# A change to a kernel

A Trainium2 kernel in Tile. Each change is traced through the code before it is run; then its result is given, and at the end why.

## The inputs

From the reference program:

~~~python
kernel_name = 'mk_metaformer_d2_conv_nchw256_4e8ece'
~~~

The reference program's inputs, by name, type and shape:

~~~text
x: float32 [2, 256, 64, 64]
L0_conv_w_qk: float32 [512, 256]
L0_conv_qk_g: float32 [512]
L0_conv_qk_b: float32 [512]
L0_conv_qk_m: float32 [512]
L0_conv_qk_v: float32 [512]
L0_conv_w_v: float32 [256, 256]
L0_conv_v_g: float32 [256]
L0_conv_v_b: float32 [256]
L0_conv_v_m: float32 [256]
L0_conv_v_v: float32 [256]
L0_conv_w_pe: float32 [256, 1, 5, 5]
L0_conv_pe_g: float32 [256]
L0_conv_pe_b: float32 [256]
L0_conv_pe_m: float32 [256]
L0_conv_pe_v: float32 [256]
L0_conv_w_proj: float32 [256, 256]
L0_conv_pr_g: float32 [256]
L0_conv_pr_b: float32 [256]
L0_conv_pr_m: float32 [256]
L0_conv_pr_v: float32 [256]
L0_ffn_U_i: float32 [256, 256]
L0_ffn_V_i: float32 [256, 256]
L0_ffn_b_i: float32 [256]
L0_ffn_U_f: float32 [256, 256]
L0_ffn_V_f: float32 [256, 256]
L0_ffn_b_f: float32 [256]
L0_ffn_U_c: float32 [256, 256]
L0_ffn_V_c: float32 [256, 256]
L0_ffn_b_c: float32 [256]
L0_ffn_U_o: float32 [256, 256]
L0_ffn_V_o: float32 [256, 256]
L0_ffn_b_o: float32 [256]
L1_conv_w_hw: float32 [32, 1, 3, 3]
L1_conv_b_hw: float32 [32]
L1_conv_w_w: float32 [32, 1, 1, 11]
L1_conv_b_w: float32 [32]
L1_conv_w_h: float32 [32, 1, 11, 1]
L1_conv_b_h: float32 [32]
L1_conv_ln_g: float32 [32]
L1_conv_ln_b: float32 [32]
L1_conv_in_proj_w: float32 [128, 32]
L1_conv_conv1d_w: float32 [64, 1, 4]
L1_conv_conv1d_b: float32 [64]
L1_conv_x_proj_w: float32 [34, 64]
L1_conv_dt_proj_w: float32 [64, 2]
L1_conv_dt_proj_b: float32 [64]
L1_conv_A_log: float32 [64, 16]
L1_conv_D: float32 [64]
L1_conv_out_proj_w: float32 [32, 64]
L1_ffn_gate_w: float32 [256, 8]
L1_ffn_gate_b: float32 [8]
L1_ffn_W1: float32 [8, 256, 512]
L1_ffn_b1: float32 [8, 512]
L1_ffn_W2: float32 [8, 512, 256]
L1_ffn_b2: float32 [8, 256]
~~~

## The kernel

This version passes the check below. Parts that the changes do not touch are left out, as marked.

~~~python
from contextlib import ExitStack
import numpy as np
import concourse.bass as bass
import concourse.tile as tile
from concourse import mybir
from concourse.bass import ds
from concourse.masks import make_identity
F32 = mybir.dt.float32
BF16 = mybir.dt.bfloat16
I32 = mybir.dt.int32
AF = mybir.ActivationFunctionType
ALU = mybir.AluOpType
AX = mybir.AxisListType
PSUM = bass.MemoryType.PSUM
P = 128
B, C, HH, WW = 2, 256, 64, 64
N = HH * WW
HEADS, HD, AREA = 8, 32, 4
NA = N // AREA
AROWS = HH // AREA
CH = 64
STEPS = N // CH
WARM = 14
# ... lines 24 to 26 left out
E, HID = 8, 512
TB, RB = 512, 256
# ... lines 29 to 38 left out
def window(d, size, lo=0, hi=None):
    hi = size if hi is None else hi
    return max(0, -(lo + d)), min(size, hi - lo - d)
class Shared:
    def __init__(self, tc, ctx, ap):
        nc = tc.nc
        cp = ctx.enter_context(tc.tile_pool(name="shared", bufs=1))
# ... lines 46 to 58 left out
        at = COL[name].start + i
# ... lines 60 to 70 left out
def area_attention(tc, sh, ap):
    nc, x = tc.nc, sh.x
    NM, NQ, GH = NA // P, NA // 512, HEADS // 2
    AREAS = [(b, a) for b in range(B) for a in range(AREA)]
    FULL, HALVES = slice(0, NA), [slice(512 * h, 512 * h + 512) for h in range(NQ)]
    with ExitStack() as ctx:
        cp = ctx.enter_context(tc.tile_pool(name="a_const", bufs=1))
        p1 = ctx.enter_context(tc.tile_pool(name="a_1", bufs=1))
# ... lines 79 to 81 left out
        ps2 = ctx.enter_context(tc.tile_pool(name="a_psum_2", bufs=1, space=PSUM))
        ctx.enter_context(tc.manual_schedule())
        for i, (b, a) in enumerate(AREAS):
# ... lines 85 to 88 left out
        for name in ("wq", "wk", "wv", "wpr"):
# ... lines 90 to 92 left out
        ones = cp.tile([P, HD], F32, name="ones")
        nc.gpsimd.memset(ones, 1.0)
# ... lines 95 to 98 left out
        held, xns, vhs, vts, qs, ks, kds, mxs, accs, ys, nms = ({} for _ in range(11))
        GROUPS = [(A, c) for A in range(len(AREAS)) for c in range(2)]
        HM = NM // NQ
# ... lines 102 to 107 left out
        def wide():
            return ps1.tile([P, 2, 512], F32, name="ps", tag="ps")
        def bank():
            return ps2.tile([P, 512], F32, name="po", tag="po")
        def temp(name, A):
            if (name, A) not in held:
                if early[0] is not None and A == 0:
# ... lines 115 to 118 left out
        def columns_of(half, part):
            return HALVES[half] if part is None else slice(512 * half + 256 * part, 512 * half + 256 * part + 256)
# ... lines 121 to 125 left out
        def area(A):
            b, a = AREAS[A]
            return x[:, :, b, a * NA : (a + 1) * NA]
        def average(src, to, half, more=None):
            ps = bank()
            for c in range(len(src)):
                nc.tensor.matmul(
                    ps, sh.mean_w, src[c][:, HALVES[half]], start=c == 0, stop=c == len(src) - 1
                )
            if more is None:
                nc.scalar.copy(to[:, HALVES[half]], ps)
            else:
                nc.scalar.activation(to[:, HALVES[half]], ps, AF.Identity, bias=more)
        def mean(A, half):
            average([area(A)[:, c] for c in range(2)], temp("pm", A), half)
        def mean_sum(A):
            mark(nc.vector.tensor_tensor(temp("pm", A), area(A)[:, 0], area(A)[:, 1], ALU.add))
# ... lines 143 to 148 left out
        def centre(A, c, at=FULL):
            if A not in xns:
                xns[A] = p1.tile([P, 2, NA], F32, name="xn")
            mark(nc.vector.tensor_tensor(xns[A][:, c, at], area(A)[:, c, at], temp("pm", A)[:, at], ALU.subtract))
        def square(A, c, at=FULL):
# ... lines 154 to 156 left out
        def root(A, part, at=FULL):
            n = (at.stop - at.start) // 32
            if part == 0:
# ... lines 160 to 163 left out
            elif part == 3:
                y = held.pop(("root", at.start))
# ... lines 166 to 169 left out
            else:
                cut = slice((part - 1) * n // 2, part * n // 2)
                y, t = held["root", at.start][:, cut], held["turned", at.start][:, cut]
                nc.gpsimd.tensor_tensor(y, t, minus_half.to_broadcast([P, n // 2]), ALU.pow)
        def scale(A, c, at=FULL):
# ... lines 175 to 177 left out
        def v_half(A, c, half):
            if A not in vhs:
                vhs[A] = p2.tile([P, 2, AROWS + 4, WW], F32, name="vh")
            ps, r0 = bank(), 2 + half * AROWS // NQ
            project(w["wv"], c, columns(xns[A]), HALVES[half], ps)
# ... lines 183 to 189 left out
        def v_tokens(A, c, half):
            blocks = bank().rearrange("p (m d) -> p m d", d=P)
            src = vhs[A][:, c, 2 : 2 + AROWS].rearrange("p r w -> p (r w)")
            if half == 0:
                vts[A, c] = p2.tile([P, NM, P], F32, name="vt")
# ... lines 195 to 198 left out
        def rows_of(wt, G, half, s, t, out, ps, part):
            A, c = GROUPS[G]
            ps = bank() if ps is None else ps
            at = columns_of(half, part)
# ... lines 203 to 205 left out
        def query(G, half, part=None, ps=None):
            if not part:
                if half == 0:
                    nms[G] = p2.tile([P, NQ, GH, NM], F32, name="nm")
                qs[G, half] = p2.tile([P, 512], F32, name=f"q{half}")
            rows_of(w["wq"], G, half, s_qk, t_qk, qs[G, half], ps, part)
        def key(G, half, ps=None):
# ... lines 213 to 220 left out
        CHUNKS += [(i, n) for i in range(HM, NM) for n in range(NQ)]
        def maxima(G, at):
            i, n = CHUNKS[at] if G == 0 else divmod(at, 2)
            keys = ks[G, n] if G == 0 else ks[G, 0] if n else kds[G]
            tiles, made = [wide(), wide()], []
            for h in range(GH):
                made.append(nc.tensor.matmul(
# ... lines 228 to 239 left out
            else:
                for h in range(GH):
# ... lines 242 to 246 left out
            return made[1].ins
        def join(G, half, eng=nc.gpsimd):
            nm = nms[G][:, :, :, HM * half : HM * half + HM]
            rest = p1.tile([P, GH, HM], F32, name="rest")
            parts = held["parts"] = p1.tile([P, GH, 3, HM], BF16, name="parts")
            least = nm[:, 0]
            if G == 0:
                nc.vector.tensor_tensor(rest, nm[:, 0], nm[:, 1], ALU.min)
                least = rest
            for i in range(2):
                eng.tensor_copy(parts[:, :, i], least)
                eng.tensor_tensor(rest if i == 0 else parts[:, :, 2], least, parts[:, :, i], ALU.subtract)
                least = rest
        def place(G, half):
            n = GH * 3 * HM
            ps = bank()[:n, :P]
            nc.tensor.matmul(
                ps, held.pop("parts").rearrange("p h k i -> p (h k i)"), ident_b, start=True, stop=True
            )
            rows = p1.tile([n, P], BF16, name="rows")
            nc.scalar.copy(rows, ps)
            mxs[G, half] = p1.tile([P, 512], BF16, name=f"mx{half}")
            for h in range(GH):
                nc.sync.dma_start(
                    mxs[G, half][HD * h : HD * h + 3].rearrange("k (i n) -> k i n", n=P),
                    rows[3 * HM * h : 3 * HM * (h + 1)],
                )
        def taps(A):
            vh, a = vhs[A], AREAS[A][1]
            for lower in range(2):
                for c in range(2):
# ... lines 278 to 283 left out
                    for k in range(25):
# ... lines 285 to 289 left out
                        part = accs[A, c][:, r0:r1, w0:w1]
                        mark(nc.vector.scalar_tensor_tensor(
                            part, vh[:, c, 2 + r0 + dy : 2 + r1 + dy, w0 + dx : w1 + dx],
                            w_pe[:, c, k : k + 1], part, ALU.mult, ALU.add,
                        ))
                        yield
# ... lines 296 to 304 stand in the diff
            to = area(A)[:, co]
            nc.scalar.activation(to, to, AF.Identity, bias=t_pr[:, co : co + 1])
        def scores(G, n, m):
            tiles, k = [wide(), wide()], ks[G, m // HM]
            for h in range(GH):
                at = slice(HD * h, HD * h + 3)
# ... lines 311 to 314 left out
            for h in range(GH):
# ... lines 316 to 319 left out
            exs = []
            for i in range(2):
                exs.append(pe.tile([P, 2, 512], F32, name=f"{'ex' if m % 4 else 'sx'}{i}", bufs=2))
                nc.scalar.activation(exs[i], tiles[i], AF.Exp, scale=HD**-0.5)
            return exs
        values_of = [None]
        def on_columns(to, h, lhs, exs, first, last):
            nc.tensor.matmul(
                to[head(h)], lhs, exs[h // 2][:, h % 2], start=first, stop=last, tile_position=(0, HD * h)
            )
        def values(G, n, m, exs):
            A, c = GROUPS[G]
            if m == 0:
                values_of[0] = ps2.tile([P, 512], F32, name="av_o")
            for h in range(GH):
                on_columns(values_of[0], h, vts[A, c][:, m, head(h)], exs, m == 0, m == NM - 1)
            if m == NM - 1:
# ... lines 337 to 346 stand in the diff
            nc.vector.reciprocal(small, turned.rearrange("p (k i) -> p k i", i=32)[:, :, 0])
            nc.vector.transpose(
                total.rearrange("p (k i) -> p k i", i=32), small.unsqueeze(2).to_broadcast([P, 512 // 32, 32])
            )
            mark(nc.vector.tensor_tensor(y, y, total, ALU.mult))
        with ExitStack() as own:
# ... lines 353 to 359 left out
            s_pr, t_pr = fold("pr", 2)
# ... lines 361 to 377 left out
            first, second = (norm(at, half) for half, at in enumerate(HALVES))
            next(first)
            next(first)
# ... lines 381 to 383 left out
            for _ in first:
                pass
            query(0, 0, None, wide()[:, 0])
            key(0, 0, wide()[:, 0])
# ... lines 388 to 394 left out
            for _ in second:
# ... lines 396 to 398 left out
            key(0, 1, wide()[:, 0])
# ... lines 400 to 409 left out
            place(0, 0)
# ... lines 411 to 417 left out
        BEFORE = {2: [(0, place, 1)], 14: [(1, place, 0)]}
        BEFORE_AREA = [{4: [(1, square_sum)], 10: [(1, scale, 1)]}, {}]
        BEHIND = [
# ... lines 421 to 426 left out
        BEHIND_AREA = [
            {
                0: [(1, mean_of_sum, 1)], 1: [(-1, shift, 0)], 3: [(0, v_tokens, 0, 1)],
                4: [(1, variance_of_sum, 0)], 5: [(1, variance_of_sum, 1), (-1, shift, 1)], 6: [(0, v_tokens, 1, 0)],
                7: [(-1, output, 0, 0)], 8: [(-1, output, 1, 0, 0)], 9: [(-1, output, 0, 1)],
                12: [(-1, output, 1, 0, 1)], 14: [(0, v_tokens, 1, 1)],
            },
            {
                1: [(1, v_half, 0, 0)], 3: [(1, v_half, 1, 0), (2, mean_sum)], 5: [(-1, output, 1, 1)],
# ... lines 436 to 439 left out
        LATE = {11: [(1, join, 0)], 15: [(2, key_difference), (1, join, 1)]}
        LATE_AREA = [
            {
                1: [(1, centre, 0), (1, centre, 1)], 2: [(1, square, 0)], 3: [(1, square, 1)],
                4: [(-1, add_taps, 1)], 5: [(1, root, 0)], 6: [(1, root, 1)], 7: [(1, root, 2)],
                9: [(1, root, 3), (1, scale, 0)],
            },
            {15: [(0, add_taps, 0)]},
        ]
        BEFORE_FIRST = {0: [(1, query, 1)], 5: [(0, place, 1)], 14: [(1, place, 0)]}
        BEHIND_FIRST = {**BEHIND[0], 0: [(1, key, 1)], 1: []}
        BEHIND_AREA_FIRST = {**BEHIND_AREA[0], 0: []}
        LATE_FIRST = {0: [(1, key_difference)], 3: [(0, join, 1)], **LATE}
        AHEAD = {t: [(1, t)] for t in range(16)}
        order = [(0, 8 + i) for i in range(8)] + [(1, i) for i in range(16)]
        AHEAD_FIRST = dict(AHEAD)
        for t in range(16):
            AHEAD_FIRST[t] = [order.pop(0) for _ in range(2 if t < 8 else 1)]
        TAPS = [
# ... lines 459 to 464 stand in the diff
        ]
        def works(G, t, *tables):
            A, c = GROUPS[G]
            mine, around = tables
            plan = [(f, G + k, a, len(GROUPS)) for k, f, *a in mine.get(t, ())]
            plan += [(f, A + k, a, len(AREAS)) for k, f, *a in around.get(t, ())]
            for f, at, a, end in plan:
                if 0 <= at < end:
                    f(at, *a)
        at_end = mybir.DependencyInfo(mybir.DependencyClass.Sync, mybir.DependencyReason.DATA)
        pending, due, total = None, {}, None
        conv = iter(())
        for g in range(16 * len(GROUPS)):
            G, t = divmod(g, 16)
            A, c = GROUPS[G]
            n, m = divmod(t, NM)
# ... lines 481 to 493 stand in the diff
                if G + k < len(GROUPS):
                    mm = maxima(G + k, at)
            if m == 0:
# ... lines 497 to 543 stand in the diff
    nc.vector.tensor_scalar(f, v, eps, None, ALU.add)
    nc.vector.tensor_scalar(a, f, -0.5, None, ALU.mult)
    nc.vector.tensor_scalar(i, f.bitcast(I32), 1, None, ALU.logical_shift_right)
    nc.vector.tensor_copy(f, i)
    nc.vector.tensor_scalar(f, f, -1.0, float(0x5F3759DF), ALU.mult, ALU.add)
    nc.vector.tensor_copy(i, f)
    y = i.bitcast(F32)
    yield y
    for _ in range(3):
# ... lines 553 to 557 left out
def three_parts(nc, pool, rest, name):
# ... lines 559 to 561 left out
    part = pool.tile(shape, BF16, name=f"{name}_part")
    for i in range(3):
        nc.vector.tensor_copy(part, rest)
        nc.vector.tensor_copy(parts[32 * i : 32 * i + 1], part[32 * i : 32 * i + 1])
        if i < 2:
            nc.vector.tensor_tensor(rest, rest, part, ALU.subtract)
    return parts
def recurrence(tc, sh, ap, mx, chunks):
    nc, x, tok = tc.nc, sh.x, sh.tok
    xn, xrows = mx.xn, mx.xrows
    M, K = B * CH, 4
    AFTER, EARLY = STEPS - 16, 4
    with ExitStack() as ctx:
        cp = ctx.enter_context(tc.tile_pool(name="r_const", bufs=1))
# ... lines 576 to 582 left out
        def halve():
            for k in range(2):
                for c in range(2):
                    nc.vector.tensor_scalar(v[:, k, c], v[:, k, c], 0.5, None, ALU.mult)
# ... lines 587 to 595 left out
        def normalise(tag, steps, again):
            with ExitStack() as own:
# ... lines 598 to 635 left out
                ready, last = measure(raw.pop(0)), None
                for g, j in enumerate(steps):
                    if g + 2 < len(steps):
                        raw[g + 2] = turn(steps[g + 2])
                    now, ready = ready, measure(raw.pop(g + 1)) if g + 1 < len(steps) else None
                    back = scale(*now)
                    if last is not None:
                        nc.scalar.copy(*last)
                    last = xs[:, :, j : j + K].rearrange("p c k m -> p c (k m)"), back.rearrange("p c k m -> p c (k m)")
                nc.scalar.copy(*last)
# ... lines 646 to 649 left out
        def run(pool, ps, m, xin, h, hc, houts, beside=None, ahead=None, kept=None, onward=None):
            late = len(houts) - (WARM if kept is not None else 0)
            def begin(j):
                banks = [ps.tile([P, 4, P], F32, name=f"z{c}") for c in range(2)]
                z = [[t[:, g, :m] for g in range(3)] for t in banks]
                if j >= late:
                    apart = beside.bank()
                    held = kept(j - late).rearrange("p c (g m) -> p c g m", g=3)
                    for c in range(2):
                        z[c][1] = apart[:, c, :m]
# ... lines 660 to 662 left out
                    nc.tensor.matmul(
                        apart[:, :, :m], sh.ident, held[:, :, 1], start=True, stop=False, skip_group_check=True
# ... lines 665 to 674 left out
            def gates(now, c, t=None, some=tuple(reversed(GATES))):
                t = pool.tile([P, 3, m], F32, name=f"t{c}") if t is None else t
                for g in some:
# ... lines 678 to 681 left out
            def next_cell(t, c):
                cell = pool.tile([P, m], F32, name=f"cell{c}")
                nc.vector.scalar_tensor_tensor(cell, t[:, 0], 1.0, t[:, 2], ALU.add, ALU.mult)
                if hc is not None:
# ... lines 686 to 694 left out
            def shift(a):
                return a.rearrange("p (b s) -> p b s", b=B)[:, :, : CH - 1]
            z, banks = begin(0)
            for j, out in enumerate(houts):
# ... lines 699 to 703 left out
                for c, g, k in order if h is not None else ():
# ... lines 705 to 708 left out
                turned = beside.turn(j - 1) if beside is not None and j else None
                if ahead is not None and ahead.main:
# ... lines 711 to 713 left out
                if ahead is not None and not ahead.main:
# ... lines 715 to 726 left out
                else:
                    parts = []
                    for c in range(2):
# ... lines 730 to 733 left out
                        if onward is None or j + 1 < len(houts):
                            two_states(out[:, c], hc_new[:, c], *parts[c])
                        else:
                            two_states(*(a[:, c, :, 1:] for a in onward[0]), *(shift(a) for a in parts[c]))
                    if onward is not None and j + 1 == len(houts):
                        for c in range(2):
                            two_states(*(a[:, c] for a in onward[1]), *parts[c])
                if turned is not None:
                    beside.add(j - 1, turned)
                    beside.tick(j > 56, j >= late)
                if ahead is not None:
                    ahead.after(j, here, banks)
                h, hc = out, hc_new
            if beside is not None:
                beside.add(len(houts) - 1, beside.turn(len(houts) - 1))
            return h, hc
        class Ahead:
            def __init__(self, xp, ps):
# ... lines 752 to 756 left out
                self.main, self.kept = False, {}
            def bank(self):
                return self.ps.tile([P, 2, C], F32, name="two", tag="two")
            def head(self, made):
                self.made = made
                self.pairs = [*range(STEPS - WARM, STEPS, 2), *range(AFTER, STEPS - WARM, 2)]
                dummy = made.tile([P, 1], F32, name="dummy")
                self.minus_half = made.tile([P, 1], F32, name="minus_half")
                nc.gpsimd.memset(self.minus_half, -0.5)
                nc.scalar.activation(dummy, sh.eps5, AF.Sqrt)
                self.take(0)
                self.measure(0)
                self.take(1)
                for i, eng, to in ((0, nc.vector, self.raw(-1)), (1, nc.gpsimd, self.raw(1))):
                    at = self.steps(i)
                    inv, less = self.inv[:, at], self.less[:, at]
                    if i == 1:
                        self.measure(1)
                    nc.scalar.activation(inv, self.mv[:, at, 1], AF.Sqrt, bias=sh.eps5)
                    nc.vector.reciprocal(inv, inv)
                    nc.vector.scalar_tensor_tensor(less, self.mv[:, at, 0], -1.0, inv, ALU.mult, ALU.mult)
                    self.head_scale(eng, i, to)
# ... lines 779 to 785 stand in the diff
                self.pool_root(self.steps(i))
                self.head_scale(nc.gpsimd, i, self.raw(i))
            def pool_root(self, at):
                inv, less = self.inv[:, at], self.less[:, at]
                nc.gpsimd.tensor_scalar(inv, self.mv[:, at, 1], 1e-5, None, ALU.add)
                nc.gpsimd.tensor_tensor(inv, inv, self.minus_half.to_broadcast([P, at.stop - at.start]), ALU.pow)
# ... lines 792 to 795 left out
            def take(self, i):
                self.turn_head(i)
                self.keep_head(i)
            def turn_head(self, i):
                self.taken = self.bank()
# ... lines 801 to 816 left out
            def head_back(self, i, xt):
                two = self.bank().rearrange("p a (b m) -> p a b m", b=2)
# ... lines 819 to 821 left out
            def back(self, j):
                if self.main:
# ... lines 824 to 829 left out
                for j0 in range(4 * (j - 1), 4 * j, 2) if 0 < j <= AFTER // 4 else ():
                    two = self.bank()
# ... lines 832 to 836 left out
            def turn_back(self, q):
                two = self.bank().rearrange("p c k -> p (c k)")[:, :C].rearrange("p (c m) -> p c m", c=2)
                back_step(two, self.xt.pop(q))
                self.back_at = q, two
            def keep_u(self, i, z):
                held = xs[:, 1, 4 + 6 * (i % 4) : 10 + 6 * (i % 4)].rearrange("p a m -> p (a m)")
                held = held.rearrange("p (c n) -> p c n", c=2)
                for c in range(2):
                    nc.scalar.copy(held[:, c], z[c][:, 0:3].rearrange("p g m -> p (g m)"))
                nc.sync.dma_start(mx.u_rows[i], held)
            def fetch_u(self, i):
                held = xs[:, :, 3 * i : 3 * i + 3].rearrange("p c a m -> p c (a m)")
# ... lines 849 to 854 stand in the diff
                    self.keep_u(j + 1, z)
                if self.main and 30 <= j < 30 + WARM:
                    self.fetch_u(j - 30)
                if not self.main and j + 2 < len(self.pairs):
                    self.keep_head(j + 2)
                    self.measure(j + 2)
                    self.head_root(j + 2)
                if not self.main:
                    self.measure_turned()
                if not self.main and j + 1 < len(self.pairs):
                    self.head_back(j + 1, self.raw(j + 1))
                if not self.main and j == 7:
                    mx.prepare(self.made, self.bank()[:, 0, : B * DI])
                if self.main and EARLY <= j + 2 < AFTER or not self.main and j >= WARM - EARLY:
                    q, two = self.back_at
                    nc.scalar.copy(xs[:, :, q], two)
                if self.main:
# ... lines 872 to 903 left out
        class Beside:
# ... lines 905 to 907 left out
            def bank(self):
                return self.ps.tile([P, 2, C], F32, name="two", tag="two")
            def turn(self, j):
                turned = self.bank()[:, 0]
# ... lines 912 to 914 left out
            def add(self, j, turned):
# ... lines 916 to 921 left out
                if j + 1 in self.ends:
                    by_pool = self.minus_half is not None and STEPS - WARM <= j < STEPS - 1
                    self.roots.append((self.pool_root if by_pool else self.root)(self.start, j + 1, self.mv))
                    self.start = j + 1
            def pool_root(self, j0, j1, mv):
                n, part = j1 - j0, slice(j0, j1)
# ... lines 928 to 930 left out
                nc.gpsimd.tensor_tensor(mx.less[:, part], mv[:, :n, 0], inv[:, :n], ALU.mult)
                nc.gpsimd.tensor_scalar(mx.less[:, part], mx.less[:, part], -1.0, None, ALU.mult)
                nc.gpsimd.tensor_scalar(mx.more[:, part], inv[:, :n], 1.0, None, ALU.add)
                self.norms += [(j0 + i, inv[:, i : i + 1]) for i in range(n)]
                yield
            def root(self, j0, j1, mv):
                n, part = j1 - j0, slice(j0, j1)
# ... lines 938 to 940 left out
                else:
                    y = self.pool.tile([P, n], F32, name="last")
# ... lines 943 to 946 left out
                nc.vector.scalar_tensor_tensor(mx.less[:, part], mv[:, :n, 0], -1.0, y, ALU.mult, ALU.mult)
                nc.vector.tensor_scalar(mx.more[:, part], y, 1.0, None, ALU.add)
                self.norms += [(j0 + i, inv[:, i : i + 1]) for i in range(n)]
                yield
            def norm(self):
                w, inv = self.norms.pop(0)
# ... lines 953 to 956 left out
            def add_norm(self, by_pool=False):
                w = self.left.pop(0)
# ... lines 959 to 963 left out
            def half_stats(self):
                while self.rest_of:
                    w = self.rest_of.pop(0)
                    nc.vector.bn_stats(mx.half[:, w, 0], tok[:, w, :P])
            def step(self):
                if self.roots and next(self.roots[0], self) is self:
                    self.roots.pop(0)
            def tick(self, fast=False, by_pool=False):
                if self.left:
                    self.add_norm(by_pool)
                for _ in range(1 + fast):
# ... lines 975 to 985 left out
        if chunks:
            made = ctx.enter_context(tc.tile_pool(name="r_made", bufs=1))
            mx.begin()
            sp = ctx.enter_context(tc.tile_pool(name="r_step", bufs=2))
# ... lines 990 to 993 left out
            first = cp.tile([P, 2, 2, M], F32, name="first")
            nc.gpsimd.memset(first, 0.0)
            ahead.head(made)
            guess, one = mx.guess, mx.one
            nc.gpsimd.memset(one, 1.0)
            tail = [xs[:, :, j] for j in range(STEPS - WARM, STEPS)]
            outs = [lambda: sp.tile([P, 2, M], F32, name="hw")] * WARM
            ways = (
                [first[:, i].rearrange("p c (b s) -> p c b s", b=B) for i in range(2)],
                [guess[:, i] for i in range(2)],
            )
            run(sp, ps, M, tail, None, None, outs, None, ahead, None, ways)
            ahead.main = True
# ... lines 1007 to 1010 left out
            h, hc = run(sp, ps, M, steps, first[:, 0], first[:, 1], steps, beside, ahead, ahead.kept.get)
            beside.rest()
            for i, t in enumerate((h, hc)):
                nc.vector.tensor_tensor(guess[:, i], guess[:, i], t, ALU.subtract)
            for b in range(B):
                last = slice(CH * (b + 1) - 1, CH * (b + 1))
                nc.gpsimd.memset(guess[:, :, :, last], 0.0)
            return beside.left
        mx.begin()
        with ExitStack() as own:
            made = own.enter_context(tc.tile_pool(name="r_made2", bufs=1))
            pc = own.enter_context(tc.tile_pool(name="r_psum_made", bufs=1, space=PSUM))
            own.enter_context(tc.manual_schedule())
            mx.prepare(made, pc.tile([P, 512], F32, name="made")[:, : B * DI])
            nc.gpsimd.memset(xn[:, :, 0:1], 0.0)
            nc.gpsimd.memset(xn[:, :, WW + 1 :], 0.0)
            halve()
        normalise("2", range(0, STEPS, K), True)
        load_tokens()
        with ExitStack() as own:
            wp = own.enter_context(tc.tile_pool(name="r_seq", bufs=1))
            sp = own.enter_context(tc.tile_pool(name="r_seq_step", bufs=2))
# ... lines 1033 to 1055 left out
def states_off(tc, guess, one, flag, ps):
# ... lines 1057 to 1065 left out
    total = ps.tile([P, 512], F32, name="total", tag="m")
    nc.tensor.matmul(total[0:1, 0:1], good, one[:, 0:1], start=True, stop=True)
    yield
    nc.vector.tensor_scalar(flag, total[0:1, 0:1], float(off.shape[1] * P), None, ALU.is_lt)
    yield
class Mixers:
    def __init__(self, tc, ctx, sh, ap, half, xrows):
# ... lines 1073 to 1075 left out
        cp = ctx.enter_context(tc.tile_pool(name="m_const", bufs=1))
# ... lines 1077 to 1085 left out
        self.half = half
# ... lines 1087 to 1097 left out
        self.ones = cp.tile([96, P], BF16, name="m_ones")
# ... lines 1099 to 1106 left out
        at = 4 * B * DI
# ... lines 1108 to 1114 left out
    def prepare(self, tp, both):
# ... lines 1116 to 1122 left out
        nc.tensor.matmul(both, *self.parts, start=True, stop=True)
        nc.vector.tensor_copy(self.w_dt, both)
# ... lines 1125 to 1133 left out
        nc.gpsimd.memset(self.ones, 1.0)
# ... lines 1135 to 1137 left out
    def add_norm(self, eng, w):
        part = self.sh.tok[:, w, :P]
        eng.tensor_scalar(part, part, self.more[:, w : w + 1], self.less[:, w : w + 1], ALU.mult, ALU.add)
    def convolutions(self, pool, ps):
        nc, xn, tok = self.tc.nc, self.xn, self.sh.tok
        def bank(name):
            return ps().tile([P, 512], F32, name=name, tag="m")
        def begin(at, n):
            pc = bank("pc").rearrange("p (c w) -> p c w", w=WW)[:, :n]
            bias = self.b_conv[:, at : at + n].unsqueeze(2).to_broadcast([96, n, WW])
            nc.tensor.matmul(pc, self.ones, bias, start=True, stop=False, skip_group_check=True)
# ... lines 1149 to 1170 left out
        def turn(at):
            pt = bank("pt").rearrange("p (i m) -> p i m", m=P)
# ... lines 1173 to 1198 left out
        bands = [at for at, _ in pieces if at is not None]
        ready = [fetch(*bands.pop(0))]
        for at, work in pieces:
            w = ready.pop(0) if at is not None else None
            if not ready and bands:
                ready.append(fetch(*bands.pop(0)))
# ... lines 1205 to 1208 left out
    def centre(self, pool, lo, hi, wide):
# ... lines 1210 to 1216 left out
        wide.tensor_tensor(halves, halves, m.unsqueeze(3).to_broadcast(all_), ALU.subtract)
        sq = pool.tile(all_, F32, name=f"c_sq{n}")
        if wide is nc.gpsimd:
            wide.tensor_tensor(sq, halves, halves, ALU.mult)
# ... lines 1221 to 1224 left out
        if wide is nc.gpsimd:
            nc.vector.tensor_scalar(v, v, 1.0 / GC, None, ALU.mult)
            *_, v = root_steps(nc, pool, v, few, 1e-5)
# ... lines 1228 to 1231 left out
        wide.tensor_tensor(halves, halves, v.unsqueeze(3).to_broadcast(all_), ALU.mult)
        yield
    def run(self, left, check=None):
# ... lines 1235 to 1238 left out
        with ExitStack() as ctx:
            p1 = ctx.enter_context(tc.tile_pool(name="m_1", bufs=1))
# ... lines 1241 to 1246 left out
            def bank(name):
                return psum[0].tile([P, 512], F32, name=name, tag="m")
            def temp(name):
                tag = "wm" if name == "rows" and temps[-1] is pt else name
# ... lines 1251 to 1254 left out
            def before_line(now, before):
                xl = now["xl"] = p2.tile([P, 4 + ML], F32, name="xl")
                if before is None:
# ... lines 1258 to 1261 left out
            def line(now, i):
                now["line"] = []
                for h in range(2):
                    part = bank("part")
                    now["line"].append(part)
                    for c in range(4):
                        at = CN * i + 4 * h + c
                        for half in range(2):
                            for b in range(B):
                                r = slice(64 * b, 64 * b + 64)
                                to = part[GC * b : GC * (b + 1), c * P : (c + 1) * P]
# ... lines 1273 to 1278 left out
            def line_out(now, apart):
                g, b_ = (sh.col(n, 0, 0, BC) for n in ("ln_g", "ln_b"))
                for h, part in enumerate(now.pop("line")):
                    for up in range(2):
                        to = now["xl"][BC * up : BC * (up + 1), 3 + up + 512 * h : 3 + up + 512 * (h + 1)]
                        if apart and up:
                            nc.vector.tensor_scalar(to, part[:BC], g, b_, ALU.mult, ALU.add)
                        else:
                            nc.scalar.activation(to, part[:BC], AF.Identity, scale=g, bias=b_)
            def gate(now, at):
                pz = now["pz", at.start] = bank("pz")
                to = slice(3 + at.start, 3 + at.stop)
                nc.tensor.matmul(pz, self.w_in[:BC, BD : 2 * BD], now["xl"][:BC, to], start=True, stop=True)
            def gate_out(now):
                zs = now["zs"] = p1.tile([P, ML], F32, name="zs")
                each_half(lambda at: nc.scalar.activation(zs[:, at], now.pop(("pz", at.start)), AF.Silu))
            def inner(now, at):
                pu = now["pu", at.start] = bank("pu")
# ... lines 1297 to 1299 left out
            def inner_out(now):
                u = now["u"] = p1.tile([P, ML], F32, name="u")
                each_half(
                    lambda at: nc.scalar.activation(u[:, at], now.pop(("pu", at.start)), AF.Silu, bias=sh.col("c1_b"))
                )
            def b_and_c(now, at):
                pbc = now["pbc", at.start] = bank("pbc")
# ... lines 1307 to 1322 left out
            def step_sizes(now, at):
                pd = now["pd", at.start] = bank("pd")
                nc.tensor.matmul(pd, self.w_dt, now["u"][:, at], start=True, stop=True)
            def absolute(now):
                e, _ = now["e"], now["top"] = temp("e"), temp("top")
# ... lines 1328 to 1330 left out
            def positive(now, at, apart):
                pd = now.pop(("pd", at.start))
                if apart:
# ... lines 1334 to 1351 left out
            def whole(now, eng):
# ... lines 1353 to 1356 left out
            parts = [{} for _ in range(N // ML)]
            first = parts[0]
            last = len(parts) - 1
            with ExitStack() as own:
                pool = own.enter_context(tc.tile_pool(name="m_pre", bufs=1))
                psum[0] = own.enter_context(tc.tile_pool(name="m_psum_m", bufs=8, space=PSUM))
                temps.append(own.enter_context(tc.tile_pool(name="m_pre_t", bufs=1)))
                before_line(first, None)
# ... lines 1365 to 1367 left out
                for _ in range(3):
# ... lines 1369 to 1376 left out
                line(first, 0)
                line_out(first, True)
                each_half(lambda at: inner(first, at))
                inner_out(first)
                nc.scalar.activation(self.a_neg, sh.prm[:, COL["A_log"]], AF.Exp)
                nc.gpsimd.tensor_scalar(self.a_neg, self.a_neg, -1.0, None, ALU.mult)
                for _ in others:
# ... lines 1384 to 1386 left out
                each_half(lambda at: step_sizes(first, at))
                absolute(first)
                exponent(first, False)
                each_half(lambda at: positive(first, at, True))
                nc.vector.tensor_scalar(first["wm"], first["e"], 1.0, None, ALU.add)
                logarithm(first)
                each_half(lambda at: b_and_c(first, at))
                b_first(first, nc.vector.tensor_copy)
                each_half(lambda at: b_rest(first, at))
                nc.vector.tensor_scalar(first["wm"], first["wm"], -1.0, None, ALU.add)
                lost(first, nc.vector)
                b_second(first)
                c_out(first, 0)
                found(first, nc.vector)
# ... lines 1401 to 1465 left out
                nc.vector.tensor_tensor(to, to, parts[i].pop("po"), ALU.add)
            def beside(i, n):
                now, new = parts[i], parts[i + 1] if i < last else None
# ... lines 1469 to 1536 left out
def experts(tc, sh, ap, out, half, left):
    nc, tok = tc.nc, sh.tok
    NH, T, K = HID // P, B * N, TB // P
    NBLK = 2 * T // RB + E - 1
    TILES, J = T // P, RB // P
    OFTEN = 2 * T // RB + E // 2
    NB = NBLK + NBLK % 2
    with ExitStack() as ctx:
        cp = ctx.enter_context(tc.tile_pool(name="e_const", bufs=1))
# ... lines 1546 to 1562 left out
        place = cp.tile([P, RB], BF16, name="place")
        nc.vector.tensor_copy(place, numbers)
        counted = cp.tile([P, NB, 2], BF16, name="counted")
# ... lines 1566 to 1585 left out
        best, total = (cp.tile([P, TILES], F32, name=n) for n in ("best", "total"))
        work = cp.tile([P, 2, TILES], F32, name="work")
        held = ctx.enter_context(ExitStack())
# ... lines 1589 to 1595 left out
        def normalise(p2, logits, halves):
            with ExitStack() as own:
# ... lines 1598 to 1701 left out
                last = gates(3)
# ... lines 1703 to 1710 left out
        def choose(p1, logits, half):
            at = slice(half * TILES // 2, (half + 1) * TILES // 2)
            pr, left, *picks = (t[:, at] for t in p1)
            of, first = (work[:, i, at] for i in range(2))
# ... lines 1715 to 1748 left out
        def route():
            with ExitStack() as own:
                p1 = own.enter_context(tc.tile_pool(name="e_r1", bufs=1))
# ... lines 1752 to 1758 left out
                with tc.tile_pool(name="e_n2", bufs=4) as p2:
                    normalise(p2, logits, [lambda h=h: choose(chosen, logits, h) for h in range(2)])
                ps = own.enter_context(tc.tile_pool(name="e_psum_r", bufs=1, space=PSUM))
                both = p1.tile(full, BF16, name="both")
                nc.vector.tensor_tensor(both, picks[0], picks[1], ALU.add)
                count = ps.tile([P, E * TILES], F32, name="count")
# ... lines 1765 to 1779 left out
                ones = p1.tile([P, E], F32, name="ones")
# ... lines 1781 to 1790 left out
                slots = p1.tile([P, TILES, 2], F32, name="slots")
# ... lines 1792 to 1794 left out
                whole = p1.tile([P, TILES, 2], I32, name="whole")
                part = p1.tile([P, TILES, 2], I32, name="part")
# ... lines 1797 to 1819 left out
                wide = [t.rearrange("p i t e -> p (i t e)").bitcast(BF16) for t in pairs]
# ... lines 1821 to 1865 left out
                space = ps.tile([P, J, C], F32, name="py")[:, 0] if lo == 0 else None
# ... lines 1867 to 1897 left out
                    py = ps.tile([P, J, C], F32, name="py")
# ... lines 1899 to 1955 left out
        def combine():
            with ExitStack() as own:
# ... lines 1958 to 1960 left out
                for g in range(T // TB):
                    b, n0 = g * TB // N, g * TB % N
                    y = [p4.tile([P, K, C], F32, name=f"y{i}") for i in range(2)]
                    for i in range(2):
                        at = i * T + g * TB
                        got = nc.sync.dma_start(y[i], results[at : at + TB].rearrange("(p k) d -> p k d", k=K))
                        for put in puts:
                            tc.add_manual_dep(got.ins, put, landed, reason="all results first")
                    po = ps.tile([P, 2, P, K], F32, name="po")
# ... lines 1970 to 1993 left out
def body(tc, ap, out):
    with ExitStack() as ctx:
        sh = Shared(tc, ctx, ap)
        area_attention(tc, sh, ap)
        own = ctx.enter_context(tc.tile_pool(name="statistics", bufs=1))
        half = own.tile([P, WW, 2, 6], F32, name="half")
# ... lines 2000 to 2028 left out
    for to in range(HH):
# ... lines 2030 to 2102 left out
~~~

## The check

Each version is built for the chip and then run in the instruction-level simulator with its race detector on. The run must end, and the outputs must be finite and agree with the reference within bounds. A version can fail by a data race, a semaphore race, a deadlock, NaN or inf, wrong values, a read of memory that it has not written, or a refusal by the build. The simulator fills memory that was never written with NaN and refuses most reads of bytes that still belong to an earlier tile. Tile gives a tile its slot at its first write; tiles of one tag take their slots in the order in which the code first writes them, while other ready work may be reordered; a deadlock over slots is found when the kernel is built.

## Change 1, to the kernel above

~~~diff
--- before.py
+++ after.py
@@ -296,9 +296,9 @@
         def add_taps(A, c):
             y = ys[A, c]
             mark(nc.vector.tensor_tensor(y, y, accs.pop((A, c)).rearrange("p r w -> p (r w)"), ALU.add))
-        def output(A, co, half, part=None):
+        def output(A, co, half, part=None, apart=False):
             at = columns_of(half, part)
-            ps, to = bank()[:, : at.stop - at.start], area(A)[:, co, at]
+            ps, to = (wide()[:, 0] if apart else bank())[:, : at.stop - at.start], area(A)[:, co, at]
             project(w["wpr"], co, lambda k: ys[A, k], at, ps)
             mark(nc.vector.scalar_tensor_tensor(to, ps, s_pr[:, co : co + 1], to, ALU.mult, ALU.add))
         def shift(A, co):
@@ -337,10 +337,18 @@
                 if n == 0:
                     ys[A, c] = p3.tile([P, NA], F32, name="y")
                 nc.scalar.copy(ys[A, c][:, HALVES[n]], values_of[0])
-        def sums(G, n, exs):
-            ps = bank()
-            for h in range(GH):
-                on_columns(ps, h, ones, exs, True, True)
+        counted = [None]
+        def count_up(n, m, exs, whole):
+            if m == 1:
+                counted[0] = bank()
+            for some in {0: (), 2: (), 5: (whole, exs)}.get(m, (exs,)):
+                for h in range(GH):
+                    on_columns(counted[0], h, ones, some, m == 1, m == NM - 1)
+        def sums(G, n, exs, ps=None):
+            if ps is None:
+                ps = bank()
+                for h in range(GH):
+                    on_columns(ps, h, ones, exs, True, True)
             y, turned, total = ys[GROUPS[G]][:, HALVES[n]], exs[0][:, 0], exs[0][:, 1]
             nc.vector.transpose(turned, ps)
             small = p1.tile([P, 512 // 32], F32, name="small")
@@ -459,6 +467,9 @@
             [3, 0, 1, 1, 1, 0, 1, 2, 2, 0, 0, 2, 3, 1, 2, 0],
             [5, 1, 2, 1, 3, 0, 3, 2, 3, 1, 2, 2, 3, 1, 2, 0],
         ]
+        TAPS_LAST = [3, *[2] * 14, 0]
+        BEHIND_AREA_LAST = {5: [(-1, output, 1, 1, None, True)], 10: [(0, shift, 0)], 13: [(0, shift, 1)]}
+        LATE_AREA_LAST = {12: [(0, add_taps, 0)]}
         TAPS_FIRST = [
             [0, 0, 0, 0, 1, 1, 1, 1, 1, 1, 2, 2, 3, 2, 3, 2],
             [2, 1, 2, 2, 2, 2, 2, 2, 2, 1, 2, 2, 2, 2, 2, 2],
@@ -481,13 +492,14 @@
             new = G == 0
             if t == 0 and c == 0:
                 conv = taps(A)
-            if g == 16 * len(GROUPS) - 3:
-                for co in range(2):
-                    to = area(A)[:, co]
-                    nc.vector.tensor_scalar(to, to, t_pr[:, co : co + 1], None, ALU.add)
+            tail = G == len(GROUPS) - 1
             exs = scores(G, n, m)
             if pending is not None:
                 values(*pending)
+                if pending[0] == len(GROUPS) - 1:
+                    count_up(*pending[1:], first)
+                    if t == NM:
+                        sums(G, 0, total, counted[0])
             works(G, t, BEFORE_FIRST if new else BEFORE, BEFORE_AREA[c])
             mm, last_op = None, latest[0]
             for k, at in (AHEAD_FIRST if new else AHEAD).get(t, ()):
@@ -497,47 +509,57 @@
                 first = exs
             if m % 4 == 0:
                 total = exs
-            if m % 4 == 3:
+            if m % 4 == 3 and not tail:
                 add = nc.gpsimd.tensor_tensor(total[1], total[1], pending[3][1], ALU.add)
                 if mm is not None:
                     tc.add_manual_dep(add.ins, mm.name, at_end, reason="beside the reductions")
                     tc.add_manual_dep(add.ins, last_op.name, at_end, reason="beside the reductions")
-            for i in ((), (0, 1), (0,), (0, 1))[m % 4]:
+            for i in ((0, 1) if m == 2 else ()) if tail else ((), (0, 1), (0,), (0, 1))[m % 4]:
                 nc.gpsimd.dma_start(total[i], exs[i], accum_op=ALU.add)
-            count = (TAPS_FIRST if A == 0 else TAPS)[c][t]
+            count = TAPS_LAST[t] if tail else (TAPS_FIRST if A == 0 else TAPS)[c][t]
             if t % 2 == 0:
                 for _ in range(count):
                     next(conv, None)
-            works(G, t, BEHIND_FIRST if new else BEHIND[c], BEHIND_AREA_FIRST if new else BEHIND_AREA[c])
+            around = BEHIND_AREA_FIRST if new else BEHIND_AREA_LAST if tail else BEHIND_AREA[c]
+            works(G, t, BEHIND_FIRST if new else BEHIND[c], around)
             if g in due:
                 sums(*due.pop(g))
             if t % 2:
                 for _ in range(count):
                     next(conv, None)
-            if m in (5, 6):
+            if m in (5, 6) and not tail:
                 mark(nc.vector.tensor_tensor(total[m - 5], total[m - 5], first[m - 5], ALU.add))
-            works(G, t, LATE_FIRST if new else LATE, LATE_AREA[c])
+            works(G, t, LATE_FIRST if new else LATE, LATE_AREA_LAST if tail else LATE_AREA[c])
             pending = G, n, m, exs
-            if m == NM - 1:
+            if m == NM - 1 and not tail:
                 due[g + 3] = G, n, total
-        values(*pending)
         last = len(AREAS) - 1
         acc = accs.pop((last, 1)).rearrange("p r w -> p (r w)")
-        for half, at in enumerate(HALVES):
-            if half == 1:
-                for g in sorted(due):
-                    sums(*due[g])
+        def with_taps(at):
             y = ys[last, 1][:, at]
             nc.vector.tensor_tensor(y, y, acc[:, at], ALU.add)
-            outs = [wide()[:, 0] for _ in range(2)]
-            for k in range(2):
-                for co, ps in enumerate(outs):
-                    nc.tensor.matmul(
-                        ps, w["wpr"][:, k, co * P : (co + 1) * P], ys[last, k][:, at], start=k == 0, stop=k == 1
-                    )
+        def outputs(at, outs, k):
+            for co, ps in enumerate(outs):
+                nc.tensor.matmul(
+                    ps, w["wpr"][:, k, co * P : (co + 1) * P], ys[last, k][:, at], start=k == 0, stop=k == 1
+                )
+        def take(at, outs):
             for co, ps in enumerate(outs):
                 to = area(last)[:, co, at]
                 nc.vector.scalar_tensor_tensor(to, ps, s_pr[:, co : co + 1], to, ALU.mult, ALU.add)
+        with_taps(HALVES[0])
+        values(*pending)
+        count_up(*pending[1:], first)
+        sums(len(GROUPS) - 1, 1, total, counted[0])
+        both = wide()
+        outs = [both[:, 0], both[:, 1]], [wide()[:, 0] for _ in range(2)]
+        for k in range(2):
+            outputs(HALVES[0], outs[0], k)
+        outputs(HALVES[1], outs[1], 0)
+        with_taps(HALVES[1])
+        take(HALVES[0], outs[0])
+        outputs(HALVES[1], outs[1], 1)
+        take(HALVES[1], outs[1])
 def root_steps(nc, pool, v, shape, eps, name="ir"):
     a, f, t = (pool.tile(shape, F32, name=f"{name}_{n}") for n in "aft")
     i = pool.tile(shape, I32, name=f"{name}_i")
@@ -779,7 +801,6 @@
                     if i == 0:
                         self.head_back(0, to)
                 nc.scalar.activation(dummy, sh.eps5, AF.Tanh)
-                halve()
             def steps(self, i):
                 return slice(self.pairs[i], self.pairs[i] + 2)
             def head_root(self, i):
@@ -849,6 +870,8 @@
                 nc.sync.dma_start(held, mx.u_rows[i])
                 self.kept[i] = held
             def after(self, j, now, z):
+                if not self.main and j == 0:
+                    halve()
                 if not self.main and j == 0:
                     self.keep_u(0, now)
                 if not self.main and z is not None:
~~~

### Trace

1. Diff, in order.
 - `output` gains `apart`: its PSUM comes from `wide()` (tag "ps") instead of `bank()` (tag "po").
 - New `count_up` keeps one `bank()` tile in `counted[0]` and accumulates ones-matmuls into it. `sums` may take that tile as `ps`.
 - New tables: `TAPS_LAST`, `BEHIND_AREA_LAST`, `LATE_AREA_LAST`.
 - Main loop: the vector bias near the end goes. `tail` (G = 15) calls `count_up` after `values`, and `sums` at t = 8.
 - Tail accumulation shrinks to two DMAs at m = 2; the GpSimd add, the m = 5 and 6 adds and `due` entries are skipped in the tail.
 - Epilogue: `with_taps`, `outputs`, `take` use two `wide()` tiles.
 - `halve()` moves from `Ahead.head` to the first `after`.

2. Sizes. NA = 1024, NM = 8, NQ = 2, HM = 4, and AREAS holds 8 entries, so there are 16 groups and the tail is G = 15, A = 7, c = 1. Each group has t = 0..15 with m = t % 8.

3. Does the count cover each of m = 0..7 once? `pending` lags one trip. m = 0 and m = 2 give `()`. m = 1, 3, 4, 6, 7 give `(exs,)`. m = 5 gives `(whole, exs)`. At m = 2, `total` is the m = 0 pair, and `nc.gpsimd.dma_start(total[i], exs[i], accum_op=ALU.add)` runs for i = 0, 1, so `first` holds m = 0 plus m = 2. The call at t = 6 passes `first`, still this half's m = 0 pair. All eight are counted once. An accumulating DMA on GpSimd is the queue the Trainium skill's DMA page requires for accumulation.

4. Are the accumulation flags sound? `start` is `m == 1` with a single `some`, once per head. Each head writes its own 32-partition column group (`tile_position=(0, HD * h)`). The Trainium skill's PSUM page says the clear is per bank and quadrant, so the four heads do not clear each other. `stop` is at m = 7. This closes.

5. Scratch in `sums` at t = 8: `total` there is the m = 4 pair, because `total = exs` comes later in the trip. Its matmul reads (values and count of m = 4) were written at t = 5. The new "sx" pair of t = 8 takes the slot of `first`, last read at t = 6. No clash.

6. How long does the counting bank live, and who else asks for one? `bank()` is `ps2.tile([P, 512], F32, name="po", tag="po")`, and `ps2` is opened with `bufs=1`. There is one "po" slot. "av_o" is a separate tag.
 - n = 0: `counted[0] = bank()` runs when pending m = 1, at t = 2. Matmuls into it follow at t = 4, 5, 6, 7 and 8, and `sums(G, 0, total, counted[0])` reads it at t = 8.
 - n = 1: taken at t = 10, finished in the epilogue.

7. Other "po" users between t = 2 and t = 8 in the tail:
 - `BEHIND_AREA_LAST` at t = 5 uses `output(..., True)`, hence `wide()`. No clash.
 - `add_taps` needs no PSUM, and `shift` is an in-place activation.
 - `BEFORE = {2: [(0, place, 1)], ...}`: at t = 2 `works(G, t, BEFORE ...)` runs after the `count_up` block. `at = 15 + 0 < 16`, so `place(15, 1)` is called, and it begins with `ps = bank()[:n, :P]`.
 - `due`: G = 14 at t = 15 sets `due[g + 3]`, g = 239, so key 242, which is 16·15 + 2. At t = 2 of the tail `sums(14, 1, total)` calls `bank()` with `ps` None.
 Both new tiles ask for the only "po" slot after `counted[0]` had its first write and before its last use.

8. Could the `count_up` at t = 2 fall after these in code? At the end of t = 1, `pending = G, n, m, exs` is (15, 0, 1, exs). At t = 2 the order is `scores`, `values`, `count_up`, then `works(... BEFORE ...)`. So `counted[0]` is written first, by the four heads of m = 1. First writes of one tag keep code order, so `place`'s tile must wait until `counted[0]` is released.

9. Can the release come first, if later work moved ahead? It needs the count matmuls of m = 4..7. The m = 4 matmul reads the exps of `scores(15, 0, 4)`, whose `k = ks[G, m // HM]` and rows `slice(HD * h, HD * h + 3)` point to the second half of maxima; the exact operand lines are left out. `place(15, 1)` is what creates `mxs[15, 1]`, through its matmul into "po", the copy to `rows` and the DMAs.
 Independently, "sx" has two slots per name. The G = 14, n = 1, m = 4 pair holds one until `sums(14, 1, total)` has used it as scratch. In the sequence (14,1,0), (14,1,4), (15,0,0), (15,0,4), the last needs the slot of (14,1,4). So exps of m = 4 wait for that `sums`, whose ones-matmuls wait for the "po" slot, which waits for the count matmul of m = 4. The circle closes on printed lines alone. `manual_schedule` also keeps the PE stream near code order, which offers no way around.

10. Second half: `counted[0]` taken at t = 10. `due` has no tail entries, `place` for G = 16 is dropped by the end test, and the area output uses `wide()`. Nothing there competes.

11. Taps: the second `TAPS` row sums to 5+1+2+1+3+0+3+2+3+1+2+2+3+1+2+0 = 31, and `TAPS_LAST` is 3 + 28 + 0 = 31. The total is unchanged. Whether c = 0 is finished by t = 12 depends on left-out lines of `taps`.

12. Epilogue: `outputs(HALVES[0], ...)` follows `with_taps(HALVES[0])`, and the first half's `sums` ran at t = 8. In the second half, k = 0 reads ys[7, 0], while k = 1 follows both `sums` and `with_taps(HALVES[1])`. The two halves of `both` are separate banks, so their starts do not meet. `halve()` at `after(0)` remains a once-only in-place change; its readers lie in left-out lines.

13. Weighing: the numbers of the count are right, but its bank is held over t = 2..8 while `place(15, 1)` and the carried-over `sums(14, 1)` need the same single slot. That wait is met at build on any order, before any value could be compared. The forecast is a deadlock over the "po" slot.

Verdict before the run: it deadlocks (chance of passing: 4 in 100).

### Result

The version deadlocked.

~~~text
DeadlockException: Deadlock detected!
Tile po_9932 (needed by I-9933, InstMatmult from kernel.py::263) is waiting for a slot of tag 'po' (without tag= or offset=, a tile's tag is its name) of pool 'a_psum_2' (bufs=1); all of that tag's slots are held by po_9927.
If the tiles on a line above must be live at the same time, raise bufs= for their tag or give some of them another tag.
  line 2122, in kernel: with tile.TileContext(nc) as tc:
~~~

## Trying a fix

Trace steps 7 to 9 found it: po_9932 is the tile of `place(15, 1)`, whose matmul I-9933 stands at line 263, and po_9927 is `counted[0]`, holding the only "po" slot. The bank must be taken after `place` and `sums(14, 1)`, at the end of t = 2.

~~~diff
--- before.py
+++ after.py
@@ -498,5 +498,6 @@
                 values(*pending)
                 if pending[0] == len(GROUPS) - 1:
-                    count_up(*pending[1:], first)
+                    if m != 2:
+                        count_up(*pending[1:], first)
                     if t == NM:
                         sums(G, 0, total, counted[0])
@@ -525,4 +526,6 @@
             if g in due:
                 sums(*due.pop(g))
+            if tail and m == 2:
+                count_up(*pending[1:], first)
             if t % 2:
                 for _ in range(count):
~~~

At t = 2 both short users of "po" now precede the counting bank in code, and neither needs a later count. `pending` still names m = 1, whose "ex" pair is counted before t = 3 wants its slot, so all eight blocks are counted once. Remaining risks are a "po" user in the left-out `BEHIND` lines, and the moved `halve()`, whose readers are not printed. A pass is more likely than not. Chance of passing: 75 in 100.

The patched version passed the check.

The run confirms the cause and the order in the patch; the patched version was not run on a chip. It cures the fault. It gives up starting the m = 1 count ahead of the trip's other work, at t = 10 too, where the trace found no competitor for "po". "The bank must be taken after" is too strong: a separate slot for `place` and the carried-over `sums` would also break the wait, if PSUM has room for it, which rests on pool lines that are left out.

## Why change 1 failed

The deciding rule is Tile's: tiles of one tag are first written in code order, and with one slot a later tile waits until the earlier one has had its last use. A holder may therefore not depend on a later tile of its own tag. Before the change `sums` took its "po" tile, filled it and read it within one call.

On a chip. The build stops while the instructions are being ordered, so no program exists and nothing reaches a chip.

On a chip. The build stops while the instructions are being ordered, so no program exists and nothing reaches a chip.

The trace in hindsight. The forecast was right and reached by the real cause. Steps 6 to 8 and the "sx" path of step 9 decided it; 242 = 16·15 + 2 and the "sx" sequence recount correctly. One statement in step 1 is false: "use two `wide()` tiles"; the epilogue calls `wide()` three times, once for `both` and twice for `outs[1]`. The false count did not touch the verdict. The first path of step 9, through `mxs[15, 1]`, is false too: group 0 calls `scores(0, 0, 4)` at t = 4 and `place(0, 1)`, which creates `mxs[0, 1]`, only at t = 5, so the m = 4 exps of a first half do not need the `place` of the second. The "sx" path needs `sums(14, 1)`, whose tile stands behind that of `place(15, 1)` for the one slot, so the tile that the message names belongs to that circle. Step 9's "keeps the PE stream near code order" was a guess. Steps 7 and 10 could not see the `BEHIND` lines, so "Nothing there competes" was unproved; the patched version, which keeps `BEHIND[c]`, settles that they do not deadlock there. The pass also settles, for the simulator, the doubts about `taps` in step 11 and `halve()` in step 12.

To carry over. When a change keeps a tile alive past later calls that take the same tag, and the tag has no free slot for them, list every such call, including table entries and work carried over from the previous group, and ask whether the holder's last use depends on any of them, also through the slots of another tag.
